# Rebalanced DMA queues and weight prefetch, row-split group-norm sums, and a column-tiled final Toeplitz convolution that skips zero column blocks

A Trainium2 kernel in Tile, reviewed for correctness before it was run.

## The reference

~~~python
import numpy as np
import jax
import jax.numpy as jnp
def _softmax(x, axis=-1):
    return jax.nn.softmax(x, axis=axis)
def _gelu(x):
    return jax.nn.gelu(x, approximate=True)
def _silu(x):
    return jax.nn.silu(x)
def _sigmoid(x):
    return jax.nn.sigmoid(x)
def _layernorm(x, axis=-1, eps=1e-5):
    m = jnp.mean(x, axis=axis, keepdims=True)
    v = jnp.var(x, axis=axis, keepdims=True)
    return (x - m) / jnp.sqrt(v + eps)
def _scatter_add(tgt, idx, src, axis=0):
    return tgt.at[idx].add(src)
def _segment_sum(src, seg, n):
    return jax.ops.segment_sum(src, seg, n)
kernel_name = 'mk_conv_preact_d4_conv_nhwc16_41741b'
def setup_inputs(seed: int = 0):
    np.random.seed(seed)
    _w = jnp.asarray
    def _rec_inputs():
        import jax
        import jax.numpy as jnp
        _gk = jax.random.key(seed)
        x = -0.006082 + 1.001 * jax.random.normal(jax.random.fold_in(_gk, 1), (4, 32, 32, 16), jnp.float32)
        return x
    x = _rec_inputs()
    def _L0_conv_setup():
        import jax, jax.numpy as jnp
        from jax import lax
        import numpy as np
        B, H, W_, C, F = (4, 32, 32, 16, 16)
        KH, KW = (3, 3)
        L = 1.0
        key = jax.random.key(seed)
        k1, k2, k3, k4 = jax.random.split(key, 4)
        inputs = jax.random.normal(k1, (B, H, W_, C), dtype=jnp.float32)
        m_scale = 1.0 / np.sqrt(H * W_ * 1)
        g_scale = 1.0 / np.sqrt(KH * KW * C)
        M = jax.random.normal(k2, (H, W_, 1, H, W_, 1), dtype=jnp.float32) * m_scale
        Wp = jax.random.normal(k3, (H, W_, 1, H, W_, 1), dtype=jnp.float32) * m_scale
        G = jax.random.normal(k4, (H, W_, KH, KW, C, F), dtype=jnp.float32) * g_scale
        return {'inputs': inputs, 'M': M, 'Wp': Wp, 'G': G}
    _L0_conv_all = _L0_conv_setup()
    _L0_conv_in = {k: v for k, v in _L0_conv_all.items() if k in ('M', 'Wp', 'G', )}
    del _L0_conv_all
    def _L1_conv_setup():
        import jax, jax.numpy as jnp
        from jax import lax
        import numpy as np
        B, H, W_, C, F = (4, 32, 32, 16, 16)
        KH, KW = (3, 3)
        L = 1.0
        key = jax.random.key(seed)
        k1, k2, k3, k4 = jax.random.split(key, 4)
        inputs = jax.random.normal(k1, (B, H, W_, C), dtype=jnp.float32)
        m_scale = 1.0 / np.sqrt(H * W_ * 1)
        g_scale = 1.0 / np.sqrt(KH * KW * C)
        M = jax.random.normal(k2, (H, W_, 1, H, W_, 1), dtype=jnp.float32) * m_scale
        Wp = jax.random.normal(k3, (H, W_, 1, H, W_, 1), dtype=jnp.float32) * m_scale
        G = jax.random.normal(k4, (H, W_, KH, KW, C, F), dtype=jnp.float32) * g_scale
        return {'inputs': inputs, 'M': M, 'Wp': Wp, 'G': G}
    _L1_conv_all = _L1_conv_setup()
    _L1_conv_in = {k: v for k, v in _L1_conv_all.items() if k in ('M', 'Wp', 'G', )}
    del _L1_conv_all
    def _L2_conv_setup():
        import jax, jax.numpy as jnp
        from jax import lax
        import numpy as np
        B, H, W_, C, F = (4, 32, 32, 16, 16)
        KH, KW = (3, 3)
        L = 1.0
        key = jax.random.key(seed)
        k1, k2, k3, k4 = jax.random.split(key, 4)
        inputs = jax.random.normal(k1, (B, H, W_, C), dtype=jnp.float32)
        m_scale = 1.0 / np.sqrt(H * W_ * 1)
        g_scale = 1.0 / np.sqrt(KH * KW * C)
        M = jax.random.normal(k2, (H, W_, 1, H, W_, 1), dtype=jnp.float32) * m_scale
        Wp = jax.random.normal(k3, (H, W_, 1, H, W_, 1), dtype=jnp.float32) * m_scale
        G = jax.random.normal(k4, (H, W_, KH, KW, C, F), dtype=jnp.float32) * g_scale
        return {'inputs': inputs, 'M': M, 'Wp': Wp, 'G': G}
    _L2_conv_all = _L2_conv_setup()
    _L2_conv_in = {k: v for k, v in _L2_conv_all.items() if k in ('M', 'Wp', 'G', )}
    del _L2_conv_all
    def _L3_conv_setup():
        import jax, jax.numpy as jnp
        import numpy as np
        ORDER = 8
        IN_DIM = 16
        OUT_DIM = 16
        B, L1, L2 = (4, 512, 512)
        key = jax.random.key(seed)
        k1, k2, k3, k4 = jax.random.split(key, 4)
        scale = 1.0 / ORDER
        x = jax.random.normal(k1, (B, L1, L2, IN_DIM), dtype=jnp.float32)
        h0 = jax.random.normal(k2, (IN_DIM, OUT_DIM, 1, 1), dtype=jnp.float32) * scale
        numerators = jax.random.normal(k3, (4, IN_DIM, OUT_DIM, ORDER, ORDER), dtype=jnp.float32) * scale
        denumerator = jax.random.normal(k4, (IN_DIM, OUT_DIM, ORDER, ORDER), dtype=jnp.float32) * scale
        return {'x': x, 'h0': h0, 'numerators': numerators, 'denumerator': denumerator}
    _L3_conv_all = _L3_conv_setup()
    _L3_conv_in = {k: v for k, v in _L3_conv_all.items() if k in ('h0', 'numerators', 'denumerator', )}
    del _L3_conv_all
    return {
        "x": x,
        "L0_conv_M": _L0_conv_in["M"],
        "L0_conv_Wp": _L0_conv_in["Wp"],
        "L0_conv_G": _L0_conv_in["G"],
        "L1_conv_M": _L1_conv_in["M"],
        "L1_conv_Wp": _L1_conv_in["Wp"],
        "L1_conv_G": _L1_conv_in["G"],
        "L2_conv_M": _L2_conv_in["M"],
        "L2_conv_Wp": _L2_conv_in["Wp"],
        "L2_conv_G": _L2_conv_in["G"],
        "L3_conv_h0": _L3_conv_in["h0"],
        "L3_conv_numerators": _L3_conv_in["numerators"],
        "L3_conv_denumerator": _L3_conv_in["denumerator"],
    }
def reference(x, L0_conv_M, L0_conv_Wp, L0_conv_G, L1_conv_M, L1_conv_Wp, L1_conv_G, L2_conv_M, L2_conv_Wp, L2_conv_G, L3_conv_h0, L3_conv_numerators, L3_conv_denumerator):
    import jax
    import jax.numpy as jnp
    def _L0_conv_ref(inputs, M, Wp, G):
        import jax, jax.numpy as jnp
        from jax import lax
        import numpy as np
        B, H, W_, C, F = (4, 32, 32, 16, 16)
        KH, KW = (3, 3)
        L = 1.0
        b, h, w, c = inputs.shape
        kh, kw, f = (G.shape[2], G.shape[3], G.shape[5])
        M2 = M[:, :, 0, :, :, 0]
        W2 = Wp[:, :, 0, :, :, 0]
        first = jnp.einsum('ijpq,bpqc->bijc', M2, inputs)
        K = jnp.transpose(G, (2, 3, 4, 0, 1, 5)).reshape(kh, kw, c, h * w * f)
        shifted = lax.conv_general_dilated(inputs, K, window_strides=(1, 1), padding='SAME', dimension_numbers=('NHWC', 'HWIO', 'NHWC'))
        shifted = shifted.reshape(b, h, w, h, w, f)
        diff = jax.nn.relu(inputs[:, :, :, None, None, :] - shifted)
        second = jnp.einsum('ijpq,bpqijc->bijc', W2, diff)
        return first - L * second
    def _L1_conv_ref(inputs, M, Wp, G):
        import jax, jax.numpy as jnp
        from jax import lax
        import numpy as np
        B, H, W_, C, F = (4, 32, 32, 16, 16)
        KH, KW = (3, 3)
        L = 1.0
        b, h, w, c = inputs.shape
        kh, kw, f = (G.shape[2], G.shape[3], G.shape[5])
        M2 = M[:, :, 0, :, :, 0]
        W2 = Wp[:, :, 0, :, :, 0]
        first = jnp.einsum('ijpq,bpqc->bijc', M2, inputs)
        K = jnp.transpose(G, (2, 3, 4, 0, 1, 5)).reshape(kh, kw, c, h * w * f)
        shifted = lax.conv_general_dilated(inputs, K, window_strides=(1, 1), padding='SAME', dimension_numbers=('NHWC', 'HWIO', 'NHWC'))
        shifted = shifted.reshape(b, h, w, h, w, f)
        diff = jax.nn.relu(inputs[:, :, :, None, None, :] - shifted)
        second = jnp.einsum('ijpq,bpqijc->bijc', W2, diff)
        return first - L * second
    def _L2_conv_ref(inputs, M, Wp, G):
        import jax, jax.numpy as jnp
        from jax import lax
        import numpy as np
        B, H, W_, C, F = (4, 32, 32, 16, 16)
        KH, KW = (3, 3)
        L = 1.0
        b, h, w, c = inputs.shape
        kh, kw, f = (G.shape[2], G.shape[3], G.shape[5])
        M2 = M[:, :, 0, :, :, 0]
        W2 = Wp[:, :, 0, :, :, 0]
        first = jnp.einsum('ijpq,bpqc->bijc', M2, inputs)
        K = jnp.transpose(G, (2, 3, 4, 0, 1, 5)).reshape(kh, kw, c, h * w * f)
        shifted = lax.conv_general_dilated(inputs, K, window_strides=(1, 1), padding='SAME', dimension_numbers=('NHWC', 'HWIO', 'NHWC'))
        shifted = shifted.reshape(b, h, w, h, w, f)
        diff = jax.nn.relu(inputs[:, :, :, None, None, :] - shifted)
        second = jnp.einsum('ijpq,bpqijc->bijc', W2, diff)
        return first - L * second
    def _L3_conv_ref(x, h0, numerators, denumerator):
        import jax, jax.numpy as jnp
        import numpy as np
        ORDER = 8
        IN_DIM = 16
        OUT_DIM = 16
        B, L1, L2 = (4, 512, 512)
        l1, l2 = (x.shape[-3], x.shape[-2])
        a = jnp.pad(denumerator, ((0, 0), (0, 0), (1, 0), (1, 0)), constant_values=1.0)
        b = jnp.pad(numerators, ((0, 0), (0, 0), (0, 0), (1, 0), (1, 0)), constant_values=0.0)
        H_truncated = jnp.fft.rfft2(b, s=(l1, l2)) / jnp.fft.rfft2(a, s=(l1, l2))
        h_truncated = jnp.fft.irfft2(H_truncated, s=(l1, l2))
        H = jnp.fft.rfft2(h_truncated, s=(2 * l1, 2 * l2))
        H_cc = H[0]
        H_full = h0 + H_cc
        X = jnp.fft.rfft2(x, s=(2 * l1, 2 * l2), axes=(-3, -2))
        Y = jnp.einsum('...hwi,ijhw->...hwj', X, H_full)
        y = jnp.fft.irfft2(Y, s=(2 * l1, 2 * l2), axes=(-3, -2))
        return y[..., :l1, :l2, :]
    def _gn(v, G=8, eps=1e-5):
        B_, H_, W_, C_ = v.shape
        g = v.reshape(B_, H_, W_, G, C_ // G)
        m = jnp.mean(g, axis=(1, 2, 4), keepdims=True)
        s = jnp.var(g, axis=(1, 2, 4), keepdims=True)
        return ((g - m) / jnp.sqrt(s + eps)).reshape(v.shape)
    def _ln_c(v, eps=1e-6):
        m = jnp.mean(v, axis=-1, keepdims=True)
        s = jnp.var(v, axis=-1, keepdims=True)
        return (v - m) / jnp.sqrt(s + eps)
    def _ln_t(v, eps=1e-5):
        m = jnp.mean(v, axis=-1, keepdims=True)
        s = jnp.var(v, axis=-1, keepdims=True)
        return (v - m) / jnp.sqrt(s + eps)
    def _to_tokens(v):
        B_, H_, W_, C_ = v.shape
        return v.reshape(B_, H_ * W_, C_)
    def _from_tokens(t, like):
        return t.reshape(like.shape)
    x = x + _L0_conv_ref(_gn(x), L0_conv_M, L0_conv_Wp, L0_conv_G)
    x = x + _L1_conv_ref(_gn(x), L1_conv_M, L1_conv_Wp, L1_conv_G)
    x = x + _L2_conv_ref(_gn(x), L2_conv_M, L2_conv_Wp, L2_conv_G)
    x = x + _L3_conv_ref(_gn(x), L3_conv_h0, L3_conv_numerators, L3_conv_denumerator)
    return x
~~~

## The kernel before

This version passed the check below.

~~~python
from contextlib import ExitStack
import concourse.bass as bass
import concourse.tile as tile
from concourse import mybir
from concourse._compat import with_exitstack
F32 = mybir.dt.float32
F32R = mybir.dt.float32r
AF = mybir.ActivationFunctionType
ALU = mybir.AluOpType
AX = mybir.AxisListType
PSUM = bass.MemoryType.PSUM
DRAM = bass.MemoryType.DRAM
P = 128
B, C, S = 4, 16, 32
NBLK = 128
TAPS = [0, 1, 3, 4, 2, 5, 6, 7, 8]
ROW = 2 * 4 * 34
RUN = ROW - 2
GC = 8
NK = S // 2 + 2
NF = S * NK
FCH = [(f, min(P, NF - f)) for f in range(0, NF, P)]
PITCH = 40
HLEN = 8 + S * PITCH
TQ = 4
@with_exitstack
def conv_stack_kernel(ctx, tc, x, M, W, G, den, num, h0, cst, dft, one, idp, idq, out):
    nc = tc.nc
    const = ctx.enter_context(tc.tile_pool(name="const", bufs=1))
    xp = ctx.enter_context(tc.tile_pool(name="xp", bufs=2))
    work = ctx.enter_context(tc.tile_pool(name="work", bufs=1))
    small = ctx.enter_context(tc.tile_pool(name="small", bufs=2))
    imp = ctx.enter_context(tc.tile_pool(name="image", bufs=1))
    wp = ctx.enter_context(tc.tile_pool(name="wp", bufs=6))
    gp = ctx.enter_context(tc.tile_pool(name="gp", bufs=1))
    gs = ctx.enter_context(tc.tile_pool(name="gs", bufs=2))
    mp = ctx.enter_context(tc.tile_pool(name="mp", bufs=4))
    junkp = ctx.enter_context(tc.tile_pool(name="junk", bufs=1))
    dram = ctx.enter_context(tc.tile_pool(name="dram", bufs=1, space=DRAM))
    ps = ctx.enter_context(tc.tile_pool(name="ps", bufs=4, space=PSUM))
    def pair_psum():
        return ps.tile([P, 2, 512], F32, tag="pt", name="pt")
    def small_psum():
        return pair_psum()[:, 0, :]
    ctx.enter_context(tc.manual_schedule())
    xs = xp.tile([P, B, NBLK], F32, tag="x", name="x")
    nc.sync.dma_start(out=xs, in_=x)
    cs = const.tile([P, 2 * P + C], F32, name="cs")
    nc.scalar.dma_start(out=cs, in_=cst)
    ident, avg, mid = cs[:, :P], cs[:, P : 2 * P], cs[:, 2 * P :]
    ys, ye, img = [], [], []
    for a in range(2):
        ys.append(const.tile([P, 3, 2, 4, 34], F32, name=f"y{a}"))
        nc.gpsimd.memset(ys[a], 0.0)
        ye.append(const.tile([P, 3, 2, 4, 34], F32, name=f"e{a}"))
        nc.gpsimd.memset(ye[a], 0.0)
        img.append(dram.tile([3, 10, C, ROW], F32, name=f"img{a}"))
    hd = dram.tile([C * C, HLEN], F32, name="hd")
    fd = dram.tile([P, B, 2, 2, S], F32, name="fd")
    td = dram.tile([NK, 2, S, 2 * P], F32, name="td")
    def group_norm(xt):
        s = small.tile([P, 2], F32, tag="s", name="s")
        nc.vector.tensor_reduce(s, xt, AX.X, ALU.add)
        yield
        pm = small_psum()
        nc.tensor.matmul(pm[:, :2], lhsT=avg, rhs=s, start=True, stop=True)
        mean = small.tile([P, 2], F32, tag="mean", name="mean")
        nc.vector.tensor_copy(mean, pm[:, :2])
        xc = work.tile([P, 2, NBLK], F32, tag="xc", name="xc")
        nc.vector.tensor_tensor(
            xc, xt, mean.unsqueeze(2).to_broadcast([P, 2, NBLK]), ALU.subtract
        )
        sq = work.tile([P, 2, NBLK], F32, tag="sq", name="sq")
        nc.vector.tensor_tensor(sq, xc, xc, ALU.mult)
        ss = small.tile([P, 2], F32, tag="ss", name="ss")
        nc.vector.tensor_reduce(ss, sq, AX.X, ALU.add)
        yield
        yield
        pv = small_psum()
        nc.tensor.matmul(pv[:, :2], lhsT=avg, rhs=ss, start=True, stop=True)
        v = small.tile([P, 2], F32, tag="v", name="v")
        nc.vector.tensor_scalar(v, pv[:, :2], 1e-5, None, ALU.add)
        r = small.tile([P, 2], F32, tag="r", name="r")
        nc.scalar.activation(r, v, AF.Sqrt)
        ri = small.tile([P, 2], F32, tag="ri", name="ri")
        nc.vector.reciprocal(ri, r)
        nc.vector.tensor_tensor(ri, ri, v, ALU.mult)
        nc.vector.tensor_tensor(r, r, ri, ALU.add)
        nc.vector.tensor_scalar(r, r, 0.5, None, ALU.mult)
        rstd = small.tile([P, 2], F32, tag="rstd", name="rstd")
        nc.vector.reciprocal(rstd, r)
        return xc, rstd.unsqueeze(2).to_broadcast([P, 2, NBLK])
    ims, yc = {}, {}
    def make_image(a, xt):
        xc, rstd = yield from group_norm(xt[:, 2 * a : 2 * a + 2])
        split = lambda t: t.rearrange("p b (cc q) -> p b cc q", q=S)
        whole, hi, lo = (ys[a][:, k, :, :, 1:33] for k in range(3))
        y = work.tile([P, 2, NBLK], F32, tag=f"yc{a}", name=f"yc{a}")
        nc.vector.tensor_tensor(y, xc, rstd, ALU.mult)
        yc[a] = y
        nc.vector.tensor_copy(hi.bitcast(F32R), split(y))
        nc.scalar.copy(whole, split(y))
        nc.vector.tensor_tensor(lo, split(y), hi, ALU.subtract)
        nc.gpsimd.tensor_copy(ye[a][96:, :, :, 1:, :], ys[a][96:, :, :, :3, :])
        nc.scalar.copy(ye[a][:32, :, :, :3, :], ys[a][:32, :, :, 1:, :])
        flat = lambda t: t.rearrange("p k b cc x -> p k (b cc x)")
        nc.sync.dma_start(
            out=img[a][:, 1:9].rearrange("k p c x -> (p c) k x"), in_=flat(ys[a])
        )
        edge = lambda p: img[a][:, p].rearrange("k c x -> c k x")
        nc.scalar.dma_start(out=edge(0), in_=flat(ye[a][7 * C :]))
        nc.scalar.dma_start(out=edge(9), in_=flat(ye[a][:C]))
        yield
        ims[a] = [
            imp.tile([P, 4, 2, 4, 34], d, tag=f"im{a}{k}", name=f"im{a}{k}")
            for k, d in enumerate((F32, F32, F32R))
        ]
        jobs = [(n // 4, n % 4, 0, TAPS[n]) for n in range(8)]
        jobs += [(2, n, 1 + n % 2, 8) for n in range(4)]
        for k, slot, which, tap in jobs:
            for half, q in enumerate((nc.sync, nc.scalar)):
                at, p = 64 * half + C * slot, 4 * half + tap // 3
                q.dma_start(
                    out=ims[a][k][at : at + C]
                    .bitcast(F32)
                    .rearrange("c l b cc x -> c l (b cc x)")[:, :, :RUN],
                    in_=img[a][which, p : p + 4, :, tap % 3 : tap % 3 + RUN].rearrange(
                        "l c x -> c l x"
                    ),
                )
    def load_m(layer, pm):
        mt = mp.tile([P, 2, 512], F32, tag="mt", name="mt")
        nc.sync.dma_start(out=mt.rearrange("k h n -> k (h n)"), in_=M[layer][:, pm])
        return mt
    def first_term(layer, xt):
        mts = [load_m(layer, 0)]
        yield
        py = small_psum()
        for b in range(B):
            nc.tensor.transpose(py[:, bass.ts(b, P)], yc[b // 2][:, b % 2, :], ident)
        yt = work.tile([P, 8, B, C], F32, tag="yt", name="yt")
        nc.vector.tensor_copy(yt, py.rearrange("k (b p c) -> k p b c", b=B, p=8))
        for pm in range(1, 4):
            mts.append(load_m(layer, pm))
            yield
        for _ in range(GC - 4):
            yield
        ft = work.tile([P, 2, 8, S], F32, tag="ft", name="ft")
        for part in range(2):
            pf = small_psum()
            for k in range(4):
                for h in range(2):
                    nc.tensor.matmul(
                        pf[64 * h : 64 * h + 64],
                        lhsT=yt[:, 4 * part + k].rearrange("k b c -> k (b c)"),
                        rhs=mts[k][:, h, :],
                        start=(k == 0),
                        stop=(k == 3),
                    )
            pv = pf.rearrange("k (cc p q) -> k cc p q", cc=2, p=8)
            if part == 0:
                nc.scalar.copy(ft, pv)
                mts = []
                for pm in range(4, 8):
                    yield
                    mts.append(load_m(layer, pm))
                for _ in range(GC - 4):
                    yield
            else:
                nc.vector.tensor_tensor(ft, ft, pv, ALU.add)
        fv = fd.rearrange("(p c) b h cc q -> h cc b c p q", p=8)
        for h in range(2):
            for b in range(B):
                for cc in range(2):
                    at = 64 * h + C * b
                    nc.scalar.dma_start(out=fv[h, cc, b], in_=ft[at : at + C, cc])
            yield
        xf = work.tile([P, B, NBLK], F32, tag="xf", name="xf")
        nc.scalar.dma_start(
            out=xf.rearrange("p b n -> p (b n)"), in_=fd.rearrange("p b h cc q -> p (b h cc q)")
        )
        yield
        xr = work.tile([P, B, NBLK], F32, tag="xr", name="xr")
        nc.gpsimd.tensor_tensor(xr, xt, xf, ALU.add)
        return xr
    gr, gt = {}, {}
    def chunk(layer, ch):
        return layer + ch // (NBLK // GC), ch % (NBLK // GC)
    def load_g(layer, ch):
        layer, ch = at = chunk(layer, ch)
        if layer == 3 or at in gr:
            return
        ga = gs.tile([P, GC, P], F32, tag="ga", name="ga")
        gb = gs.tile([P, GC, P], F32, tag="gb", name="gb")
        g9 = gp.tile([P, GC, P], F32, tag="g9", name="g9")
        src = G[layer][:, bass.ts(ch, GC * P)]
        for half in range(2):
            rows = slice(64 * half, 64 * half + 64)
            nc.sync.dma_start(out=ga[rows].rearrange("r n m -> r (n m)"), in_=src[:64])
            nc.sync.dma_start(out=gb[rows].rearrange("r n m -> r (n m)"), in_=src[64:P])
        nc.sync.dma_start(
            out=g9.rearrange("r n m -> r (n m)"),
            in_=src[P : P + C].unsqueeze(0).to_broadcast([8, C, GC * P]),
        )
        gr[at] = ga, gb, g9
    def prepare_g(layer, ch):
        at = chunk(layer, ch)
        if at[0] == 3 or at in gt:
            return
        ga, gb, g9 = gr[at]
        gv = ga.rearrange("r n (p f) -> r (n p) f", f=C)
        nc.gpsimd.tensor_tensor(
            gv, gv, mid.unsqueeze(1).to_broadcast([P, GC * 8, C]), ALU.subtract
        )
        gn = gs.tile([P, GC, P], F32R, tag="gn", name="gn")
        nc.scalar.copy(gn, g9)
        for r in (32, 96):
            lo = gn[r : r + 32]
            nc.vector.tensor_tensor(lo, g9[r : r + 32], lo.bitcast(F32), ALU.subtract)
        gt[at] = ga, gb, gn
    wts = []
    def load_w():
        layer, at = divmod(len(wts), NBLK // 2)
        if layer == 3:
            return
        cc, q = divmod(2 * at, S)
        wt = wp.tile([P, 2, S * S], F32, tag="w", name="w")
        src = W[layer][cc, :, q : q + 2, :].rearrange("p k m -> p (k m)")
        nc.sync.dma_start(
            out=wt.rearrange("p k m -> p (k m)"),
            in_=src.unsqueeze(1).to_broadcast([8, C, 2 * S * S]),
        )
        wts.append(wt)
    todo = []
    def step():
        todo[:] = [t for t in todo if next(t, t) is not t]
    def drain():
        while todo:
            step()
    def conv_layer(layer, xt, finish, side=()):
        acc = [work.tile([P, 2, NBLK], F32, tag=f"acc{a}", name=f"acc{a}") for a in range(2)]
        xn = xp.tile([P, B, NBLK], F32, tag="x", name="x")
        result = {}
        def beside():
            result["xr"] = yield from first_term(layer, xt)
            yield from side
        beside = beside()
        last = range(NBLK - GC, NBLK)
        jobs = [(range(GC), (0, 1)), (range(GC), (2, 3))]
        jobs += [(range(blk, blk + GC), range(B)) for blk in range(GC, NBLK - GC, GC)]
        jobs += [(last, (0, 1)), (last, (2, 3))]
        for job, (blks, batches) in enumerate(jobs):
            pairs = job < 2, job >= len(jobs) - 2
            for k, blk in enumerate(blks):
                if any(pairs):
                    if k in ((4, 6) if job != len(jobs) - 2 else (0, 2)):
                        load_w()
                elif k % 2 == 0:
                    load_w()
                if job:
                    if k == 1:
                        load_g(layer, blk // GC + 1)
                    if k == 6:
                        prepare_g(layer, blk // GC + 1)
                wt = wts[64 * layer + blk // 2][:, blk % 2, :]
                for b in batches:
                    pt = pair_psum()
                    for n, (w, im) in enumerate(zip(gt[layer, blk // GC], ims[b // 2])):
                        for half in range(2):
                            rows = slice(64 * half, 64 * half + 64)
                            nc.tensor.matmul(
                                pt[:, half, :],
                                lhsT=w[rows, blk % GC, :],
                                rhs=im[rows, :, b % 2, :, :S],
                                start=n == 0,
                                stop=n == 2,
                            )
                    junk = junkp.tile([P, S * S], F32, tag="junk", name="junk")
                    nc.vector.scalar_tensor_tensor(
                        junk,
                        pt.rearrange("p h m -> p (h m)"),
                        0.0,
                        wt,
                        ALU.min,
                        ALU.mult,
                        accum_out=acc[b // 2][:, b % 2, blk : blk + 1],
                    )
                    step()
                if not any(pairs):
                    next(beside, None)
            if pairs[1]:
                a = batches[0] // 2
                two = slice(2 * a, 2 * a + 2)
                nc.vector.tensor_tensor(xn[:, two], result["xr"][:, two], acc[a], ALU.add)
                drain()
                todo.append(finish(a, xn))
                step()
        return xn
    def impulse_response():
        with tc.tile_pool(name="fs", bufs=1) as fs, tc.tile_pool(name="ft", bufs=1) as ft:
            table = fs.tile([P, 2, NF], F32, name="table")
            ab = fs.tile([P, 2 * P], F32, name="ab")
            ones = fs.tile([P, len(FCH), 2], F32, name="ones")
            inv = fs.tile([P, 2, P], F32, name="inv")
            for h, coefficients in enumerate((den, num)):
                rows = slice(64 * h, 64 * h + 64)
                nc.scalar.dma_start(out=ab[rows], in_=coefficients)
                nc.scalar.dma_start(out=table[rows], in_=dft)
                nc.scalar.dma_start(out=inv[rows], in_=idp)
            nc.scalar.dma_start(out=ones, in_=one)
            H = fs.tile([P, len(FCH), 2, 2 * P], F32, name="H")
            yield
            yield
            for ch, (f0, nf) in enumerate(FCH):
                pab = pair_psum()
                for ri in range(2):
                    for h in range(2):
                        rows = slice(64 * h, 64 * h + 64)
                        nc.tensor.matmul(
                            pab[:nf, h, bass.ts(ri, 2 * P)],
                            lhsT=table[rows, ri, f0 : f0 + nf],
                            rhs=ab[rows],
                            start=True,
                            stop=True,
                        )
                s = ft.tile([P, 2, 2, 2 * P], F32, tag="s", name="s")
                for ri in range(2):
                    nc.scalar.activation(
                        s[:nf, 0, ri],
                        pab[:nf, 0, bass.ts(ri, 2 * P)],
                        AF.Identity,
                        bias=ones[:nf, ch, ri : ri + 1],
                    )
                nc.scalar.copy(s[:nf, 1], pab[:nf, 1].rearrange("p (r n) -> p r n", r=2))
                yield
                ar, ai, br, bi = s[:nf, 0, 0], s[:nf, 0, 1], s[:nf, 1, 0], s[:nf, 1, 1]
                hr, hi = H[:nf, ch, 0], H[:nf, ch, 1]
                d = ft.tile([P, 2 * P], F32, tag="d", name="d")[:nf]
                t = ft.tile([P, 2 * P], F32, tag="t", name="t")[:nf]
                mul = lambda o, u, w: nc.gpsimd.tensor_tensor(o, u, w, ALU.mult)
                mul(d, ar, ar)
                mul(t, ai, ai)
                nc.gpsimd.tensor_tensor(d, d, t, ALU.add)
                yield
                nc.vector.reciprocal(d, d)
                mul(hr, br, ar)
                mul(t, bi, ai)
                nc.gpsimd.tensor_tensor(hr, hr, t, ALU.add)
                mul(hr, hr, d)
                mul(hi, bi, ar)
                mul(t, br, ai)
                nc.gpsimd.tensor_tensor(hi, hi, t, ALU.subtract)
                mul(hi, hi, d)
                yield
            for ch, (f0, nf) in enumerate(FCH):
                tiles = nf // 64
                pk = pair_psum()
                for ri in range(2):
                    for h in range(tiles):
                        rows = slice(64 * h, 64 * h + 64)
                        nc.tensor.matmul(
                            pk[:, h, : 2 * P],
                            lhsT=inv[rows, ri, :],
                            rhs=H[rows, ch, ri, :],
                            start=ri == 0,
                            stop=ri == 1,
                        )
                s = ft.tile([P, 2, 2, 2 * P], F32, tag="s", name="s")[:, 0, :tiles]
                nc.scalar.copy(s, pk[:, :tiles, : 2 * P])
                for h in range(tiles):
                    kx = 4 * ch + 2 * h
                    nc.scalar.dma_start(
                        out=td[kx : kx + 2].rearrange("k r p n -> (k r p) n"), in_=s[:, h]
                    )
                yield
        with tc.tile_pool(name="fs2", bufs=1) as fs:
            v = fs.tile([P, S, 64], F32, name="v")
            inv = fs.tile([P, P], F32, name="inv")
            hs = fs.tile([64, 2, 64, PITCH], F32, name="hs")
            h0s = fs.tile([64, 2, 64], F32, name="h0s")
            nc.gpsimd.memset(hs, 0.0)
            nc.gpsimd.memset(h0s, 0.0)
            nc.scalar.dma_start(out=inv, in_=idq)
            for l in range(2):
                nc.scalar.dma_start(out=h0s[32 * l : 32 * l + 1], in_=h0[l : l + 1])
            rows = td.rearrange("k r p (u m) -> u (k r) p m", u=4)
            for u in range(4):
                g = 32 * u
                nc.scalar.dma_start(out=v[g : g + 1], in_=rows[u, 0:1])
                nc.scalar.dma_start(out=v[g + 1 : g + 2], in_=rows[u, 32:33])
                nc.scalar.dma_start(out=v[g + 2 : g + 32], in_=rows[u, 2:32])
            yield
            yield
            yield
            for part in range(4):
                pq = pair_psum()
                for h in range(2):
                    two = slice(64 * h, 64 * h + 64)
                    nc.tensor.matmul(
                        pq[:, h, :],
                        lhsT=inv[two],
                        rhs=v[two, bass.ts(part, 8)].rearrange("g p m -> g (p m)"),
                        start=True,
                        stop=True,
                    )
                nc.scalar.copy(
                    hs[:, :, :, bass.ts(part, 8)],
                    pq[:64].rearrange("q h (p m) -> q h m p", p=8),
                )
                yield
            nc.gpsimd.tensor_tensor(hs[:, :, :, 0], hs[:, :, :, 0], h0s, ALU.add)
            nc.scalar.dma_start(
                out=hd[:, :8].rearrange("(n m) r -> n m r", m=4), in_=hs[:, 0, :4, S:]
            )
            for h in range(2):
                for l in range(2):
                    n = 64 * (2 * h + l)
                    nc.scalar.dma_start(
                        out=hd[n : n + 64, 8:].rearrange("m (q r) -> q m r", r=PITCH),
                        in_=hs[32 * l : 32 * l + 32, h],
                    )
            yield
    def load_toeplitz(k):
        t = tp.tile([P, C, TQ * PITCH], F32, tag="t", name="t")
        hv = hd.rearrange("(j i) t -> i j t", j=C)
        for p in range(8):
            at = 8 + k * TQ * PITCH - p
            (nc.sync, nc.scalar)[p % 2].dma_start(
                out=t[p * C : (p + 1) * C], in_=hv[:, :, at : at + TQ * PITCH]
            )
        return t
    load_g(0, 0)
    load_w()
    images = [make_image(a, xs) for a in range(2)]
    for _ in range(4):
        next(images[0])
    prepare_g(0, 0)
    todo.append(images[0])
    drain()
    for _ in range(3):
        load_w()
    todo.append(images[1])
    step()
    xs = conv_layer(0, xs, make_image, impulse_response())
    xs = conv_layer(1, xs, make_image)
    y3 = const.tile([P, 4, 31 + S, B], F32, name="y3")
    nc.gpsimd.memset(y3, 0.0)
    def norm3(a, xt):
        xc, rstd = yield from group_norm(xt[:, 2 * a : 2 * a + 2])
        nc.vector.tensor_tensor(
            y3[:, :, 31:, 2 * a : 2 * a + 2].rearrange("p cc q b -> p b cc q"),
            xc.rearrange("p b (cc q) -> p b cc q", q=S),
            rstd.rearrange("p b (cc q) -> p b cc q", q=S),
            ALU.mult,
        )
    tp = ctx.enter_context(tc.tile_pool(name="tp", bufs=3))
    ts = []
    def toeplitz():
        for k in range(3):
            ts.append(load_toeplitz(k))
            yield
    xs = conv_layer(2, xs, norm3, toeplitz())
    drain()
    xr = work.tile([P, 4, S, B], F32, tag="xf", name="xr")
    nc.scalar.copy(xr, xs.rearrange("p b (cc q) -> p cc q b", q=S))
    px = small_psum()
    for cc in range(4):
        nc.tensor.transpose(
            px[:, bass.ts(cc, P)], xr[:, cc].rearrange("p q b -> p (q b)"), ident
        )
    xo = work.tile([P, S, C], F32, tag="xo", name="xo")
    nc.scalar.copy(xo, px.rearrange("n (r j) -> n r j", j=C))
    po = small_psum()
    pov = po.rearrange("n (j r) -> n j r", j=C)
    for k in range(S // TQ):
        if k and k + 2 < S // TQ:
            ts.append(load_toeplitz(k + 2))
        t = ts[k]
        for q in range(TQ):
            dq = k * TQ + q
            for cc in range(4):
                nc.tensor.matmul(
                    pov[:, :, 8 * cc :],
                    lhsT=y3[:, cc, 31 - dq : 31 - dq + S, :].rearrange("p q b -> p (q b)"),
                    rhs=t[:, :, q * PITCH : q * PITCH + S - 8 * cc],
                    start=(dq == 0 and cc == 0),
                    stop=(dq == S - 1 and cc == 3),
                )
    nc.vector.tensor_tensor(xo, xo, pov.rearrange("n j r -> n r j"), ALU.add)
    nc.sync.dma_start(out=out, in_=xo)
def _tables():
    import numpy as np
    at = np.arange(P)
    same = (at[:, None] % C) // 2 == (at[None, :] % C) // 2
    mid = (at % 64 >= 3 * C)[:, None] * np.eye(C)[at % C]
    cst = np.concatenate([np.eye(P), same / (16.0 * NBLK), mid], 1).astype(np.float32)
    at = np.arange(S)
    turn = 2 * np.pi * (np.outer(at, at) % S) / S
    cos, sin = np.cos(turn), np.sin(turn)
    kx, ky = (v.ravel() for v in np.meshgrid(np.arange(NK), at, indexing="ij"))
    kx = np.minimum(kx, S // 2)
    u, v = (w.ravel() for w in np.meshgrid(np.arange(9), np.arange(9), indexing="ij"))
    inner = (u > 0) & (v > 0)
    ph = 2 * np.pi * ((ky[None] * u[:, None] + kx[None] * v[:, None]) % S) / S
    dft = np.stack([np.cos(ph[inner]), -np.sin(ph[inner])], 1)
    one = np.zeros((len(FCH) * P, 2))
    one[:NF] = np.stack([np.cos(ph[~inner]).sum(0), -np.sin(ph[~inner]).sum(0)], 1)
    one = one.reshape(len(FCH), P, 2).transpose(1, 0, 2)
    idp = np.zeros((2, S, 2, 2, 2, S))
    for k in range(2):
        idp[k, :, 0, k, 0], idp[k, :, 0, k, 1] = cos, sin
        idp[k, :, 1, k, 0], idp[k, :, 1, k, 1] = -sin, cos
    row = np.stack([cos[: S // 2], -sin[: S // 2]], 1).reshape(S, S) * 2
    row[0] /= 2
    row[1] = cos[S // 2]
    idq = np.zeros((4, S, P))
    for k in range(4):
        idq[k, :, S * (k % 2) : S * (k % 2 + 1)] = row / (S * S)
    tables = cst, dft, one, idp.reshape(64, 2, P), idq.reshape(P, P)
    return [np.asarray(t, np.float32) for t in tables]
def kernel(**inputs):
    import numpy as np
    import concourse.bacc as bacc
    from concourse.bass_utils import run_bass_kernel_spmd
    cst, dft, one, idp, idq = _tables()
    arrays = {
        "x": np.asarray(inputs["x"]).reshape(B, 4, 8, S, C).transpose(2, 4, 0, 1, 3).reshape(P, B, NBLK)
    }
    for i in range(3):
        m = np.asarray(inputs[f"L{i}_conv_M"]).reshape(4, 8, S, 4, 8, S)
        g = np.asarray(inputs[f"L{i}_conv_G"]).reshape(4, 8, S, 9, C, C)
        arrays[f"M{i}"] = m.transpose(3, 5, 4, 0, 1, 2).reshape(P, 8, S * S)
        w = np.asarray(inputs[f"L{i}_conv_Wp"]).reshape(4, 8, S, 4, 8, S)
        arrays[f"W{i}"] = w.transpose(0, 1, 2, 4, 3, 5).reshape(4, 8, S, S * S)
        arrays[f"G{i}"] = g[:, :, :, TAPS].transpose(3, 4, 0, 2, 1, 5).reshape(9 * C, NBLK * P)
    d = np.asarray(inputs["L3_conv_denumerator"]).transpose(2, 3, 1, 0)
    n = np.asarray(inputs["L3_conv_numerators"])[0].transpose(2, 3, 1, 0)
    arrays["den"], arrays["num"] = d.reshape(64, 2 * P), n.reshape(64, 2 * P)
    h0 = np.asarray(inputs["L3_conv_h0"]).reshape(C, C).T
    arrays["h0"] = h0.reshape(2, 2, 64).transpose(1, 0, 2)
    arrays.update(cst=cst, dft=dft, one=one, idp=idp, idq=idq)
    nc = bacc.Bacc("TRN2", target_bir_lowering=False, num_devices=1)
    arrays = {f"in_{k}_dram": np.ascontiguousarray(v) for k, v in arrays.items()}
    t = {
        k: nc.dram_tensor(k, v.shape, mybir.dt.from_np(v.dtype), kind="ExternalInput").ap()
        for k, v in arrays.items()
    }
    t = {k[3:-5]: v for k, v in t.items()}
    out = nc.dram_tensor("out_0_dram", (P, S, C), F32, kind="ExternalOutput").ap()
    with tile.TileContext(nc) as tc:
        conv_stack_kernel(
            tc, t["x"], *([t[f"{k}{i}"] for i in range(3)] for k in "MWG"),
            t["den"], t["num"], t["h0"], *(t[k] for k in ("cst", "dft", "one", "idp", "idq")), out,
        )
    r = run_bass_kernel_spmd(nc, [arrays], core_ids=[0])
    got = r.results[0]["out_0_dram"].reshape(S, B, S, C)
    return np.ascontiguousarray(got.transpose(1, 2, 0, 3))
~~~

## The change

The change shortens start-up, layer transitions and the tail of the four-layer stack. Group-norm sums run as two 64-row matmuls, image gathers are spread over three DMA queues with the edge-dependent ones last, and several transfers move from the scalar to the gpsimd queue. The first weight and filter loads are split or moved so that the first blocks can start sooner. The last convolution drops output column blocks that see only padding, packs the rest as 32-column matmuls into separate PSUM quadrants, and prefetches five Toeplitz tiles instead of three.

~~~diff
--- before.py
+++ after.py
@@ -22,8 +22,9 @@
 FCH = [(f, min(P, NF - f)) for f in range(0, NF, P)]
 PITCH = 40
 HLEN = 8 + S * PITCH
 TQ = 4
+TB = 5
 @with_exitstack
 def conv_stack_kernel(ctx, tc, x, M, W, G, den, num, h0, cst, dft, one, idp, idq, out):
     nc = tc.nc
     const = ctx.enter_context(tc.tile_pool(name="const", bufs=1))
@@ -57,16 +58,22 @@
         img.append(dram.tile([3, 10, C, ROW], F32, name=f"img{a}"))
     hd = dram.tile([C * C, HLEN], F32, name="hd")
     fd = dram.tile([P, B, 2, 2, S], F32, name="fd")
     td = dram.tile([NK, 2, S, 2 * P], F32, name="td")
+    def group_sums(s):
+        pt = pair_psum()
+        for h in range(2):
+            rows = slice(64 * h, 64 * h + 64)
+            nc.tensor.matmul(pt[:, h, :2], lhsT=avg[rows], rhs=s[rows], start=True, stop=True)
+        return pt
     def group_norm(xt):
         s = small.tile([P, 2], F32, tag="s", name="s")
         nc.vector.tensor_reduce(s, xt, AX.X, ALU.add)
         yield
-        pm = small_psum()
-        nc.tensor.matmul(pm[:, :2], lhsT=avg, rhs=s, start=True, stop=True)
+        pm = group_sums(s)
         mean = small.tile([P, 2], F32, tag="mean", name="mean")
-        nc.vector.tensor_copy(mean, pm[:, :2])
+        nc.vector.tensor_copy(mean, pm[:, 0, :2])
+        nc.vector.tensor_tensor(mean, mean, pm[:, 1, :2], ALU.add)
         xc = work.tile([P, 2, NBLK], F32, tag="xc", name="xc")
         nc.vector.tensor_tensor(
             xc, xt, mean.unsqueeze(2).to_broadcast([P, 2, NBLK]), ALU.subtract
         )
@@ -75,12 +82,12 @@
         ss = small.tile([P, 2], F32, tag="ss", name="ss")
         nc.vector.tensor_reduce(ss, sq, AX.X, ALU.add)
         yield
         yield
-        pv = small_psum()
-        nc.tensor.matmul(pv[:, :2], lhsT=avg, rhs=ss, start=True, stop=True)
+        pv = group_sums(ss)
         v = small.tile([P, 2], F32, tag="v", name="v")
-        nc.vector.tensor_scalar(v, pv[:, :2], 1e-5, None, ALU.add)
+        nc.vector.tensor_scalar(v, pv[:, 0, :2], 1e-5, None, ALU.add)
+        nc.vector.tensor_tensor(v, v, pv[:, 1, :2], ALU.add)
         r = small.tile([P, 2], F32, tag="r", name="r")
         nc.scalar.activation(r, v, AF.Sqrt)
         ri = small.tile([P, 2], F32, tag="ri", name="ri")
         nc.vector.reciprocal(ri, r)
@@ -114,21 +121,22 @@
         ims[a] = [
             imp.tile([P, 4, 2, 4, 34], d, tag=f"im{a}{k}", name=f"im{a}{k}")
             for k, d in enumerate((F32, F32, F32R))
         ]
-        jobs = [(n // 4, n % 4, 0, TAPS[n]) for n in range(8)]
-        jobs += [(2, n, 1 + n % 2, 8) for n in range(4)]
-        for k, slot, which, tap in jobs:
-            for half, q in enumerate((nc.sync, nc.scalar)):
-                at, p = 64 * half + C * slot, 4 * half + tap // 3
-                q.dma_start(
-                    out=ims[a][k][at : at + C]
-                    .bitcast(F32)
-                    .rearrange("c l b cc x -> c l (b cc x)")[:, :, :RUN],
-                    in_=img[a][which, p : p + 4, :, tap % 3 : tap % 3 + RUN].rearrange(
-                        "l c x -> c l x"
-                    ),
-                )
+        taps = [(n // 4, n % 4, 0, TAPS[n]) for n in range(8)]
+        taps += [(2, n, 1 + n % 2, 8) for n in range(4)]
+        jobs = [(half, *tap) for tap in taps for half in range(2)]
+        jobs.sort(key=lambda job: job[4] // 3 == 2 * job[0])
+        for n, (half, k, slot, which, tap) in enumerate(jobs):
+            at, p = 64 * half + C * slot, 4 * half + tap // 3
+            (nc.sync, nc.scalar, nc.gpsimd)[n % 3].dma_start(
+                out=ims[a][k][at : at + C]
+                .bitcast(F32)
+                .rearrange("c l b cc x -> c l (b cc x)")[:, :, :RUN],
+                in_=img[a][which, p : p + 4, :, tap % 3 : tap % 3 + RUN].rearrange(
+                    "l c x -> c l x"
+                ),
+            )
     def load_m(layer, pm):
         mt = mp.tile([P, 2, 512], F32, tag="mt", name="mt")
         nc.sync.dma_start(out=mt.rearrange("k h n -> k (h n)"), in_=M[layer][:, pm])
         return mt
@@ -172,12 +180,12 @@
         for h in range(2):
             for b in range(B):
                 for cc in range(2):
                     at = 64 * h + C * b
-                    nc.scalar.dma_start(out=fv[h, cc, b], in_=ft[at : at + C, cc])
-            yield
-        xf = work.tile([P, B, NBLK], F32, tag="xf", name="xf")
-        nc.scalar.dma_start(
+                    nc.gpsimd.dma_start(out=fv[h, cc, b], in_=ft[at : at + C, cc])
+            yield
+        xf = work.tile([P, B, NBLK], F32, tag="ft", name="xf")
+        nc.gpsimd.dma_start(
             out=xf.rearrange("p b n -> p (b n)"), in_=fd.rearrange("p b h cc q -> p (b h cc q)")
         )
         yield
         xr = work.tile([P, B, NBLK], F32, tag="xr", name="xr")
@@ -185,9 +193,9 @@
         return xr
     gr, gt = {}, {}
     def chunk(layer, ch):
         return layer + ch // (NBLK // GC), ch % (NBLK // GC)
-    def load_g(layer, ch):
+    def load_g(layer, ch, other=None):
         layer, ch = at = chunk(layer, ch)
         if layer == 3 or at in gr:
             return
         ga = gs.tile([P, GC, P], F32, tag="ga", name="ga")
@@ -196,9 +204,9 @@
         src = G[layer][:, bass.ts(ch, GC * P)]
         for half in range(2):
             rows = slice(64 * half, 64 * half + 64)
             nc.sync.dma_start(out=ga[rows].rearrange("r n m -> r (n m)"), in_=src[:64])
-            nc.sync.dma_start(out=gb[rows].rearrange("r n m -> r (n m)"), in_=src[64:P])
+            (other or nc.sync).dma_start(out=gb[rows].rearrange("r n m -> r (n m)"), in_=src[64:P])
         nc.sync.dma_start(
             out=g9.rearrange("r n m -> r (n m)"),
             in_=src[P : P + C].unsqueeze(0).to_broadcast([8, C, GC * P]),
         )
@@ -218,20 +226,23 @@
             lo = gn[r : r + 32]
             nc.vector.tensor_tensor(lo, g9[r : r + 32], lo.bitcast(F32), ALU.subtract)
         gt[at] = ga, gb, gn
     wts = []
-    def load_w():
+    def load_w(parts=1):
         layer, at = divmod(len(wts), NBLK // 2)
         if layer == 3:
             return
         cc, q = divmod(2 * at, S)
         wt = wp.tile([P, 2, S * S], F32, tag="w", name="w")
         src = W[layer][cc, :, q : q + 2, :].rearrange("p k m -> p (k m)")
-        nc.sync.dma_start(
-            out=wt.rearrange("p k m -> p (k m)"),
-            in_=src.unsqueeze(1).to_broadcast([8, C, 2 * S * S]),
-        )
         wts.append(wt)
+        n = 2 * S * S // parts
+        for k in range(parts):
+            nc.sync.dma_start(
+                out=wt.rearrange("p k m -> p (k m)")[:, bass.ts(k, n)],
+                in_=src[:, bass.ts(k, n)].unsqueeze(1).to_broadcast([8, C, n]),
+            )
+            yield
     todo = []
     def step():
         todo[:] = [t for t in todo if next(t, t) is not t]
     def drain():
@@ -253,16 +264,17 @@
             pairs = job < 2, job >= len(jobs) - 2
             for k, blk in enumerate(blks):
                 if any(pairs):
                     if k in ((4, 6) if job != len(jobs) - 2 else (0, 2)):
-                        load_w()
+                        list(load_w())
                 elif k % 2 == 0:
-                    load_w()
-                if job:
-                    if k == 1:
-                        load_g(layer, blk // GC + 1)
-                    if k == 6:
-                        prepare_g(layer, blk // GC + 1)
+                    list(load_w())
+                if len(wts) == 3 and k == 3:
+                    list(load_w())
+                if k == (3 if job == 0 else 1):
+                    load_g(layer, blk // GC + 1)
+                if job and k == 6:
+                    prepare_g(layer, blk // GC + 1)
                 wt = wts[64 * layer + blk // 2][:, blk % 2, :]
                 for b in batches:
                     pt = pair_psum()
                     for n, (w, im) in enumerate(zip(gt[layer, blk // GC], ims[b // 2])):
@@ -385,14 +397,13 @@
                 nc.scalar.dma_start(out=h0s[32 * l : 32 * l + 1], in_=h0[l : l + 1])
             rows = td.rearrange("k r p (u m) -> u (k r) p m", u=4)
             for u in range(4):
                 g = 32 * u
-                nc.scalar.dma_start(out=v[g : g + 1], in_=rows[u, 0:1])
-                nc.scalar.dma_start(out=v[g + 1 : g + 2], in_=rows[u, 32:33])
-                nc.scalar.dma_start(out=v[g + 2 : g + 32], in_=rows[u, 2:32])
-            yield
-            yield
-            yield
+                nc.gpsimd.dma_start(out=v[g : g + 1], in_=rows[u, 0:1])
+                nc.gpsimd.dma_start(out=v[g + 1 : g + 2], in_=rows[u, 32:33])
+                nc.gpsimd.dma_start(out=v[g + 2 : g + 32], in_=rows[u, 2:32])
+            for _ in range(6):
+                yield
             for part in range(4):
                 pq = pair_psum()
                 for h in range(2):
                     two = slice(64 * h, 64 * h + 64)
@@ -408,38 +419,38 @@
                     pq[:64].rearrange("q h (p m) -> q h m p", p=8),
                 )
                 yield
             nc.gpsimd.tensor_tensor(hs[:, :, :, 0], hs[:, :, :, 0], h0s, ALU.add)
-            nc.scalar.dma_start(
+            nc.gpsimd.dma_start(
                 out=hd[:, :8].rearrange("(n m) r -> n m r", m=4), in_=hs[:, 0, :4, S:]
             )
             for h in range(2):
                 for l in range(2):
                     n = 64 * (2 * h + l)
-                    nc.scalar.dma_start(
+                    nc.gpsimd.dma_start(
                         out=hd[n : n + 64, 8:].rearrange("m (q r) -> q m r", r=PITCH),
                         in_=hs[32 * l : 32 * l + 32, h],
                     )
             yield
     def load_toeplitz(k):
         t = tp.tile([P, C, TQ * PITCH], F32, tag="t", name="t")
         hv = hd.rearrange("(j i) t -> i j t", j=C)
+        ts.append(t)
         for p in range(8):
             at = 8 + k * TQ * PITCH - p
             (nc.sync, nc.scalar)[p % 2].dma_start(
                 out=t[p * C : (p + 1) * C], in_=hv[:, :, at : at + TQ * PITCH]
             )
-        return t
-    load_g(0, 0)
-    load_w()
+            yield
+    load_g(0, 0, nc.scalar)
     images = [make_image(a, xs) for a in range(2)]
     for _ in range(4):
         next(images[0])
     prepare_g(0, 0)
     todo.append(images[0])
     drain()
-    for _ in range(3):
-        load_w()
+    for parts in (2, 1, 1):
+        list(load_w(parts))
     todo.append(images[1])
     step()
     xs = conv_layer(0, xs, make_image, impulse_response())
     xs = conv_layer(1, xs, make_image)
@@ -452,42 +463,71 @@
             xc.rearrange("p b (cc q) -> p b cc q", q=S),
             rstd.rearrange("p b (cc q) -> p b cc q", q=S),
             ALU.mult,
         )
-    tp = ctx.enter_context(tc.tile_pool(name="tp", bufs=3))
+    tp = ctx.enter_context(tc.tile_pool(name="tp", bufs=TB))
     ts = []
+    order = [1, 7, 6, 5, 4, 3, 2, 0]
     def toeplitz():
-        for k in range(3):
-            ts.append(load_toeplitz(k))
-            yield
+        for k in order[:TB]:
+            for _ in load_toeplitz(k):
+                yield
+                yield
     xs = conv_layer(2, xs, norm3, toeplitz())
     drain()
-    xr = work.tile([P, 4, S, B], F32, tag="xf", name="xr")
+    xr = work.tile([P, 4, S, B], F32, tag="ft", name="xr")
     nc.scalar.copy(xr, xs.rearrange("p b (cc q) -> p cc q b", q=S))
     px = small_psum()
     for cc in range(4):
         nc.tensor.transpose(
             px[:, bass.ts(cc, P)], xr[:, cc].rearrange("p q b -> p (q b)"), ident
         )
     xo = work.tile([P, S, C], F32, tag="xo", name="xo")
     nc.scalar.copy(xo, px.rearrange("n (r j) -> n r j", j=C))
-    po = small_psum()
-    pov = po.rearrange("n (j r) -> n j r", j=C)
-    for k in range(S // TQ):
-        if k and k + 2 < S // TQ:
-            ts.append(load_toeplitz(k + 2))
-        t = ts[k]
-        for q in range(TQ):
-            dq = k * TQ + q
+    banks = [pair_psum(), pair_psum()]
+    po, other = banks[0][:, 0], {1: banks[0][:, 1], 2: banks[1][:, 0], 3: banks[1][:, 1]}
+    def add(block, tile, bank):
+        out = xo[32 * block : 32 * block + 32]
+        src = bank[32 * tile : 32 * tile + 32].rearrange("n (j r) -> n r j", j=C)
+        nc.vector.tensor_tensor(out, out, src, ALU.add)
+    slots = [
+        [[(None, None, q)] for q in range(TQ)],
+        [[(0, i + 1, 3)] + [(t, t, i) for t in range(1, 4)] for i in range(3)],
+        [[(0, 2, 2 + i), (1, 3, 2 + i), (2, 2, i), (3, 3, i)] for i in range(2)],
+        [[(t, 3, t) for t in range(4)]],
+    ]
+    group = lambda tile, block: (tile, block) if tile != block else None
+    every = [group(*m[:2]) for k in order for slot in slots[k // 2] for _ in range(4) for m in slot]
+    done = 0
+    for n, k in enumerate(order):
+        if n and n + TB - 1 < len(order):
+            list(load_toeplitz(order[n + TB - 1]))
+        for slot in slots[k // 2]:
             for cc in range(4):
-                nc.tensor.matmul(
-                    pov[:, :, 8 * cc :],
-                    lhsT=y3[:, cc, 31 - dq : 31 - dq + S, :].rearrange("p q b -> p (q b)"),
-                    rhs=t[:, :, q * PITCH : q * PITCH + S - 8 * cc],
-                    start=(dq == 0 and cc == 0),
-                    stop=(dq == S - 1 and cc == 3),
-                )
-    nc.vector.tensor_tensor(xo, xo, pov.rearrange("n j r -> n r j"), ALU.add)
+                for tile, block, q in slot:
+                    at = 31 - TQ * k - q
+                    if tile is None:
+                        bank, cols, width = po, slice(0, P), S
+                    else:
+                        bank = po if tile == block else other[block]
+                        cols, width = slice(32 * tile, 32 * tile + 32), 8
+                        at += 8 * block
+                    nc.tensor.matmul(
+                        bank[cols].rearrange("n (j r) -> n j r", j=C)[:, :, 8 * cc :],
+                        lhsT=y3[:, cc, at : at + width, :].rearrange("p q b -> p (q b)"),
+                        rhs=ts[n][:, :, q * PITCH : q * PITCH + S - 8 * cc],
+                        start=group(tile, block) not in every[:done],
+                        stop=group(tile, block) not in every[done + 1 :],
+                    )
+                    done += 1
+        if k == 6:
+            add(3, 2, other[3])
+        elif k == 4:
+            add(3, 1, other[3])
+        elif k == 2:
+            for block in range(1, 4):
+                add(block, 0, other[block])
+    nc.vector.tensor_tensor(xo, xo, po.rearrange("n (j r) -> n r j", j=C), ALU.add)
     nc.sync.dma_start(out=out, in_=xo)
 def _tables():
     import numpy as np
     at = np.arange(P)
~~~

## The check

The check is the build for the chip, then a run in the instruction-level simulator with its race detector on. The run must end, and the outputs must be finite and agree with the reference within bounds. The ways it can end:

A. it passes
B. a data race: two accesses to the same memory (SBUF, PSUM or DRAM) that nothing orders, a PSUM bank conflict among them
C. a semaphore race: a wait that different increments can meet, or an increment or clear that is not ordered with a wait and can change what the wait sees
D. deadlock or hang: instructions wait on each other for ever, whether the build finds the cycle, the simulator stops, or the run times out
E. NaN or inf turns up in an output or on the way
F. wrong values: finite, but they differ from the reference by more than the check allows
G. a read of memory that was never written or still holds another tile's data, or an access out of bounds
H. the build refuses the kernel: no space, an operand or instruction that the hardware rules do not allow, or a check of the builder such as low-precision accumulation
I. the chip stops the program with an error

## The review, before the run

**Final convolution, coverage.** An output block of 8 columns needs only `dq <= 8*block+7`.
- For k=2,3, q=3 goes to tile 0 for blocks 1..3, and q=0..2 go to tile t for block t. That is 12 pairs.
- For k=4,5, block 2 uses tiles 0 and 2 and block 3 uses tiles 1 and 3. That is 8 pairs.
- For k=6,7, block 3 uses all four tiles.

Nothing is missing or doubled. The index `31 - TQ*k - q + 8*block` lies between 24 and 47, so with width 8 it stays inside the 63 columns of `y3`.

**Start flags.** `every` is built in the same nesting order as the loops. `group(None, None)` is None, so the full matmuls and the diagonal tiles form one group in `po`.
- `order` begins with k=1, whose first matmul (cc=0) covers 128 partitions and all 512 columns. Later 32-partition writes therefore accumulate.
- The side groups (0,1), (0,2), (0,3), (1,3) and (2,3) each begin at cc=0, full width.
- (0,3), (1,3) and (2,3) share a bank but lie in different quadrants. The Trainium skill's PSUM page says a start clears bits per bank and quadrant. `first_term` already interleaves two groups in one bank this way.

**Partial reads.** Group (2,3) ends with k=6, (1,3) with k=4, and the tile-0 groups with k=2. Each `add` follows its group's last matmul. PE later writes other quadrants of that bank, but both accesses are to one tile, and Tile orders same-bank pairs. In `add`, one input is SBUF at `32*block` and the other PSUM at `32*tile`. The skill's VectorE page limits differing start partitions only between SBUF inputs.

**Toeplitz slots.** The side generator needs 80 yields after `first_term`'s 19, against 112 `next(beside, None)` calls, so five tiles are issued. At n=1, 2, 3 the loads take the slots of `ts[0..2]`, whose matmuls are already emitted. `ts[n]` matches `order[n]`.

**Impulse response.** It now has 33 yields, so 19+33 is still under 112. Tile tracks the `td` and `hd` dependencies across queues. The largest gpsimd store has 32*64 runs, about 128 per DMA engine.

**Weights.** Three tiles are loaded up front, and the fourth at k=3 of job 0, before its use at k=6. Loads at k=4 and k=6 make six, equal to `bufs=6`. The seventh comes in job 1 at k=4, after `wts[0]`'s last use at k=1. Every call wraps the generator in `list`.

**Filters.** `load_g` in job 0 takes the slot of the previous layer's chunk 15, whose matmuls are already emitted; `g9` was consumed by `prepare_g`. The repeat in job 1 returns early.

**Shared `ft` slot.** `xf` takes the slot after the sixteen stores that read `ft`. It also waits for those stores through `fd`. Sizes match at 2 KiB. The next `ft` waits for the `xr` add, which is earlier in program order, so there is no cycle.

**Group norm.** The two row tiles write different banks of one pair tile, and the halves are summed. The variance adds epsilon once.

**Image jobs.** All 24 remain. Those touching pages 0 or 9 sort last. The float32r tile is bitcast, so no cast occurs on gpsimd.

**Names.** The local `tile` shadows the module only inside `conv_stack_kernel`, which never uses the module.

**SBUF, least trusted.** Per partition:

| Pool | Bytes |
|---|---|
| const | 18176 |
| xp | 4096 |
| work | 14336 |
| small | 448 |
| images | 26112 |
| wp | 49152 |
| gp | 4096 |
| gs | 24576 |
| mp | 16384 |
| junk | 4096 |
| tp (5 × 10240) | 51200 |

The total is 212672. The skill's SBUF page gives about 208 KiB usable, or 212992, which leaves 320 bytes. Without folding `xf` into `ft` it would not fit. A hidden reservation above 320 bytes would make the build refuse it.

Other residual doubts are a simulator objection to reading a bank while another quadrant's group is open, and the 32-wide column tile at partition 96.

Chances: A 83%, B 3%, C 1%, D 2%, E 1%, F 2%, G 1%, H 6%, I 1%.

Forecast: A

## The result

The version passed the check. It also gave the right result on a Trainium2 chip.

## Which parts matter

Each of these was run through the same check:

- the change without its part at lines 79 to 179 (from `pv = small_psum()`) of the kernel before: was refused by the build ("ValueError: Not enough space for pool "tp" with 50 kb per partition, max_allocated=0 in MemoryType.SB. There was 48.15625 kb per partition left /   Pool allocated at kernel.py:466 /   line 590, in kernel: conv_stack_kernel(")
- the change without its part at lines 431 to 489 (from `return t`) of the kernel before: was refused by the build ("IndexError: list index out of range /   line 563, in kernel: conv_stack_kernel( /   line 456, in conv_stack_kernel: xs = conv_layer(0, xs, make_image, impulse_response())")

## Why

The version passes because each tight resource still fits and every reordered accumulation keeps its first and last matmul in the right place. The two runs with a part left out bear on only two of the points below.

**SBUF space.** Five Toeplitz tiles need 5 × 16 × 160 × 4 = 51200 bytes per partition, the tool's 50 kb. With lines 79 to 179 as before, `xf` keeps its own tag in `work`, and the build stops with 48.15625 kb left. That is 49312 bytes, 1888 too few. Giving `xf` `tag="ft"` frees 2048 bytes, so the fit holds with 160 bytes over. By the same sum, leaving the final `xr` at `tag="xf"` would bring the slot back (not run).

**The shared slot.** `xf` is first written by the load from `fd`. That load needs the sixteen stores that read `ft`, both through `fd` and through the slot. `xf` is read by the `xr` add, which stands in code before the next layer's `nc.scalar.copy(ft, pv)`. No write waits on a later reader.

**Weight loads as a generator.** `load_w` now does nothing until it is advanced, so each caller writes `list(load_w())` or `list(load_w(parts))`. With lines 431 to 489 as before, the bare `load_w()` calls remain and the build ends in an IndexError from `conv_layer(0, ...)`. The code accounts for it: `wts` is still empty when `wts[64 * layer + blk // 2]` is read at the first block. That run stops there and says nothing about the new Toeplitz loop.

**Weight slots.** Three tiles are loaded up front, then one each at k = 3, 4 and 6 of job 0, which fills `bufs=6`. The seventh is requested at k = 4 of job 1, after `wts[0]` is last read at k = 1.

**Start flags.** `order` begins with 1, whose first matmul has cc = 0 and covers all 128 partitions and all 512 columns of `po`. The diagonal 32-partition matmuls share its group through `if tile != block else None`, so they accumulate. If 7 came first, the start would cover quadrant 3 alone. The later matmuls of that group in quadrants 0 to 2, which carry no start, would then depend on old written-bits (not run). The Trainium skill's PSUM page says that a matmul without a start adds wherever the bit is still set.

**Early adds.** Group (2,3) occurs only for k = 7 and 6, (1,3) for k = 7 to 4, and the tile-0 groups last for k = 2. The `add` calls after k = 6, 4 and 2 match. Moving one a step earlier would drop terms (not run). The read and later writes to other quadrants of `other[3]` touch one PSUM tile, which Tile orders by bank. The race detector raised nothing.

**Toeplitz tiles.** `first_term` has 19 yields and the side generator 80. The 112 `next(beside, None)` calls suffice, so `ts` holds `order[:5]`. At n = 1, 2 and 3 the loads reuse the slots of `ts[0]`, `ts[1]` and `ts[2]`, whose matmuls already stand earlier in code. Without the `if n` test, trip 0 would load `order[4]` again and shift `ts` (not run).

**What is not settled.** No run isolates the `add` schedule, the order of `order`, the extra yields before reading `v`, or the move of image gathers to three queues. Those rest on reading the code and on the whole version passing. Nor does anything shown say where the 160 bytes between the review's table and the tool's figure go.

## On a chip

The review's doubt was that the simulator might object to reading a bank while another quadrant's group is open. The simulator passed the version, so the doubt was not borne out, and the version also gave the right result on a Trainium2 chip. By the skill's PSUM page, a misplaced start flag raises no error on the chip; it shows as wrong numbers, which can depend on the bits left behind. A simulator pass alone would rest on its written-bit model for that.

## The review in hindsight

The forecast was right. Two steps carry it: the count of which (tile, block) groups end at k = 6, 4 and 2, and the SBUF table with its remark "Without folding `xf` into `ft` it would not fit." The first run with a part left out confirms that remark.

There is one real flaw, in the margin. The review says the total "leaves 320 bytes". The tool reports 48.15625 kb left with the separate `xf` slot. Adding back 2048 bytes and taking off 51200 leaves 160. The table therefore misses 160 bytes that nothing shown accounts for. The review hedged against "A hidden reservation above 320 bytes", and the hidden amount stayed below that, so the verdict stood.

The line "Every call wraps the generator in `list`" was a short check that mattered. The second run shows what unadvanced calls do.

## What to carry to other kernels

When a change raises a pool's `bufs`, add up every pool per partition and treat a margin of a few hundred bytes as uncertain; here one 2 KiB tag decided between a build and a refusal. When a helper becomes a generator, check that every caller advances it, because a bare call does nothing. When matmuls are split over quadrants of one bank, check that the first one issued in each bank and quadrant carries the start. Check also that each early read follows the last matmul of its group.
